# A change to a kernel

A Trainium2 kernel in raw Bass. Each change is traced through the code before it is run; then its result is given, and at the end why.

## The inputs

From the reference program:

~~~python
kernel_name = 'mk_adj_resnorm_d2_adj_r2_282e44'
~~~

The reference program's inputs, by name, type and shape:

~~~text
x: float32 [8, 1024, 128]
adj: float32 [1024, 1024]
L0_gnn_W1: float32 [128, 256]
L0_gnn_W2: float32 [256, 512]
L0_gnn_W3: float32 [512, 128]
L1_gnn_Wg0: float32 [128, 128]
L1_gnn_bg0: float32 [128]
L1_gnn_Wg1: float32 [128, 128]
L1_gnn_bg1: float32 [128]
L1_gnn_Wih: float32 [4, 512, 128]
L1_gnn_Whh: float32 [4, 512, 128]
L1_gnn_bih: float32 [4, 512]
L1_gnn_bhh: float32 [4, 512]
~~~

## The kernel

This version passes the check below. Parts that the changes do not touch are left out, as marked.

~~~python
from collections import namedtuple
from contextlib import ExitStack
import numpy as np
import concourse.bass as bass
import concourse.mybir as mybir
F32 = mybir.dt.float32
F32R = mybir.dt.float32r
I32 = mybir.dt.int32
ALU = mybir.AluOpType
ACT = mybir.ActivationFunctionType
P = 128
BANK = 512
BANKS = 8
HI, LO = 0, 1
EPS = 1e-5
NEWTON = 3
LN_STEPS = 2 + 3 + 3 * NEWTON
SKIPS = 4
GI, GF, GG, GO = range(4)
def build(nc, x, adj_t, w1, w2, w3, wg0, bg0, wg1, bg1, wih_t, whh_t, bih, bhh, out):
    B, N, F = x.shape
    H1, H2 = w1.shape[1], w2.shape[1]
    MT = N // P
    HALVES = N // BANK
    K2, K3 = H1 // P, H2 // P
    PAIRS = B // 2
# ... lines 27 to 29 left out
    with ctx:
        base = (nc.sbuf_base + 63) // 64 * 64
        top = [base]
        def place(nbytes):
            at = top[0]
            top[0] += (nbytes + 63) // 64 * 64
            return at
        def sb(name, shape, dt, at=None):
            size = 4 * int(np.prod(shape[1:]))
            return nc.alloc_sbuf_tensor_at(name, shape, dt, offset=place(size) if at is None else at)
        KB = 1024
# ... lines 41 to 48 left out
        h2 = sb("h2", [P, 2, K3, N], F32R, big_at)
        adj_raw = sb("adj_raw", [P, MT, N], F32, big_at)
        lw = sb("lw", [P, 2, 2 * SKIPS - 1, G4], F32R, big_at)
        rowsum = sb("rowsum", [P, N], F32R, big_at + 28 * KB)
        r2_at = place(16 * KB)
        y2 = sb("y2", [P, 2, K2, N], F32R, r2_at)
        w0_raw = sb("w0_raw", [P, H1 + K2 * H2 + K3 * F], F32, r2_at)
        tile_sum = sb("tile_sum", [P, N], F32, r2_at + 4 * N)
        z = sb("z", [P, 2, N], F32R, r2_at)
        hs_at = r2_at + 8 * KB
        HTW = N + 2
        h0 = sb("h0", [P, 2, N], F32R, hs_at)
        r3_at = place(16 * KB)
        s3 = sb("s3", [P, 2, MT, 2, F], F32R, r3_at)
# ... lines 63 to 65 left out
        w3s = sb("w3s", [P, K3, 2, F], F32R, w0_at + 8 * (H1 + K2 * H2))
# ... lines 67 to 77 left out
        wg_raw = sb("wg_raw", [P, 4, F], F32, wg_raw_at)
        wgs = sb("wgs", [P, 2, 2, F], F32R)
        cross_at = place(2 * KB)
        cross = sb("cross", [P, 2, 2, F], F32, cross_at)
        bparts = sb("bparts", [P, 2, 2, F], F32R, cross_at)
        bias0 = [sb("bias0_a", [P, BANK], F32, cross_at), sb("bias0_b", [P, BANK], F32, wg_raw_at)]
        brow = sb("brow", [P, 2, F], F32R)
        ident_f = sb("ident_f", [P, P], F32)
        ident = sb("ident", [P, P], F32R)
        ones = sb("ones", [P, P], F32R)
        lb_raw = sb("lb_raw", [P, 2, SKIPS * 4], F32)
        lb = sb("lb", [P, SKIPS * 4], F32)
        sel = sb("sel", [P, 4], F32)
        s3full = sb("s3full", [P, 2, F], F32)
        stats = sb("stats", [P, 16, 6], F32)
        mv = sb("mv", [P, 16, 2], F32)
        took_wait = sb("took_wait", [P, 2], F32)
        newton = sb("newton", [P, 3, 16], F32)
        assert top[0] <= nc.sbuf_usable_end
        ps = ctx.enter_context(nc.psum_tensor("ps", [P, BANKS, BANK], F32))
        def sem(name):
            return ctx.enter_context(nc.semaphore(name))
# ... lines 100 to 105 left out
        eye_set = sem("eye_set")
        const_set = sem("const_set")
        own = sem("own")
# ... lines 109 to 113 left out
        a_mm, a_hi, a_lo = sem("a_mm"), sem("a_hi"), sem("a_lo")
# ... lines 115 to 130 left out
        out_ready = sem("out_ready")
        half_ready = sem("half_ready")
        out_done = sem("out_done")
        A1, P1, A2, P2, P3, A3 = HALVES, MT * H1 // BANK, HALVES * K2, HALVES * K3, MT // 2, MT // 2
        A_MM = A1 + P1 + A2 + P2 + P3
        A_LO = A_MM + 1
        A_MM_PAIR, A_LO_PAIR = 2 * A_MM + A3, 2 * A_LO + A3
        A_HI_PAIR = 2 * A_LO
        A_PRE = 1 + MT + 2
        W1_AT = 5
        assert A_MM_PAIR % BANKS == 0
        def a_lo_of(q):
            if q < 0:
                return a_lo_of(q + A_MM_PAIR) - A_LO_PAIR
            if q >= 2 * A_MM:
                return 2 * A_LO + (q - 2 * A_MM) + 1
            j, r = divmod(q, A_MM)
            return j * A_LO + r + 1 + (r >= A1 + P1 + A2)
        LW = 2 * SKIPS - 1
        B_PRE = MT
        ADDED = 7
        B_MM = 8
        GB = 6
        def splits(slot):
            return slot < B - 1
        def b_lo_of(slot, r):
            return r + 1 + (r >= 6 and splits(slot))
        Step = namedtuple("Step", "stream p s w0 nw n back held")
        X, Y, Z = 0, 1, 2
        def step(stream, p, s, w0=0, back=None, nw=None, held=False):
            nw = nw or min(N // p, BANK)
            return Step(stream, p, s, w0, nw, nw + nw % 2, (2 if stream == X else 1) if back is None else back,
                        held)
        def finished_by(item, begun):
            begun.append(item)
            last = len(begun) - item.held
            ended, begun[:] = begun[:last], begun[last:]
            return ended
        SLOT = [step(Y, 1, 0), ("stats", 3), ("adj_x", 0, 0, 8), ("ahead",), step(X, 3, 0),
# ... lines 170 to 175 left out
        DRAIN = [("adj_x", 0, 0, 4), step(Y, 1, 0, held=True), step(X, 3, 0), ("adj_x", 0, 4, 8),
# ... lines 177 to 181 left out
        LAST = [step(Z, 1, 0), step(Y, 3, 1, back=2, held=True), step(Z, 1, 0, BANK),
# ... lines 183 to 190 left out
        SLOTS = B + 1
# ... lines 192 to 219 left out
        def gates_of(s):
            return (GI, GG, GO) if s == 0 else (GI, GG, GF, GO)
        def steps_of(slot):
            return [item for item in items(slot) if isinstance(item, Step)]
        def count(slot, name):
            return sum(item[0] == name for item in items(slot) if not isinstance(item, Step))
        CELL_STEPS = (2, 4)
        PER_SLOT = {
# ... lines 228 to 236 left out
        AHEAD = {k: [sum(f(m) for m in range(n)) for n in range(SLOTS + 1)] for k, f in PER_SLOT.items()}
        LOOP0 = 3
        TURNS = (B - 1 - LOOP0) // 2
        PER_TURN = {k: v[LOOP0 + 2] - v[LOOP0] for k, v in AHEAD.items()}
        assert PER_TURN["gate"] % GB == 0
        FIN_PRE = 2
        def ahead(what, slot, turn, more=0):
            n = AHEAD[what][slot] + more
            return n if turn is None else turn * PER_TURN[what] + n
        def batch_of(slot, turn, back):
            n = slot - back
            return n if turn is None else turn * 2 + n
        def slots(eng, body):
            for slot in range(LOOP0):
                body(slot, None)
            with eng.Fori(0, TURNS) as turn:
                for slot in (LOOP0, LOOP0 + 1):
                    body(slot, turn)
            for slot in range(LOOP0 + 2 * TURNS, SLOTS):
                body(slot, None)
        def before(slot, k, same):
            back, at = 0, k
            while True:
                own_steps = steps_of(slot - back)
                for i in range(at - 1, -1, -1):
                    if same(own_steps[i], back):
                        return sum(len(steps_of(slot - b)) for b in range(1, back + 1)) + k - i
                back += 1
                if slot - back < 1:
                    return None
                at = len(steps_of(slot - back))
        def needs(slot, k):
            u = steps_of(slot)[k]
            if u.s > 0:
                return before(slot, k, lambda v, b: b + v.back == u.back
                              and (v.p, v.s, v.w0) == (u.p, u.s - 1, u.w0))
            if u.p == 1:
                return None
            return before(slot, k, lambda v, b: b + v.back == u.back and (v.p, v.s) == (u.p - 1, u.p - 2))
        def span(u, n=None):
            at = u.w0 % BANK
            return slice(at, at + (n or u.n))
        def h_in(slot, back):
            return ht_last if slot - back == B - 1 else ht[:, :, (slot - back) % 2, :]
        def gates_in(stream):
            return gates_last if stream == Z else gates[:, stream]
        def hstep_in(stream):
            return hstep_last if stream == Z else hstep[:, :, stream]
        def place_before(slot, k):
            u = steps_of(slot)[k]
            return before(slot, k, lambda v, b: v.stream == u.stream and span(v).start < span(u).stop
                          and span(u).start < span(v).stop)
        def columns(u, nw):
            first = u.w0 * u.p + u.s
            return slice(first, first + u.p * (nw - 1) + 1, u.p)
        def loop_slot_steps_match():
            for slot in (LOOP0, LOOP0 + 1):
                for k in range(len(steps_of(slot))):
                    assert needs(slot, k) == needs(slot + 2, k)
        loop_slot_steps_match()
        def whh(p):
            return SKIPS + p - 2
        def f32(ap):
            return ap.bitcast(F32)
# ... lines 301 to 335 left out
        def _(pool):
            nc.gpsimd.memset(ident_f[:], 1.0).then_inc(eye_set, 1)
            pool.wait_ge(eye_set, 1)
            nc.gpsimd.affine_select(out=ident_f[:], in_=ident_f[:], compare_op=ALU.is_equal, fill=0.0,
                                    base=0, pattern=[[-1, P]], channel_multiplier=1).then_inc(eye_set, 1)
        @block.tensor
        def _(pe):
            def product(dst, stat, mov, start, stop):
                pe.matmul(dst, stat(HI), mov(HI), start=start, stop=False)
                pe.matmul(dst, stat(HI), mov(LO), start=False, stop=False)
                return pe.matmul(dst, stat(LO), mov(HI), start=False, stop=stop)
            def adj_by(dst, src, half, m0=0, m1=MT, tile_ready=None):
                for m in range(m0, m1):
                    if tile_ready is not None:
                        tile_ready(m)
                    last = product(dst, lambda i: src(i, m),
                                   lambda i: adj[:, i, m, half * BANK:(half + 1) * BANK], m == 0, m == MT - 1)
                return last
            def pair_products(it, first=False):
                waited = [-A_PRE]
                def lo_reached(n):
                    if n > waited[0]:
                        waited[0] = n
                        pe.wait_ge(a_lo, it * A_LO_PAIR + (A_PRE + n))
                def bank_free(q):
                    lo_reached(a_lo_of(q - BANKS))
                for j in range(2):
# ... lines 363 to 367 left out
                    if first and j == 0:
                        for m in range(MT):
                            lo_reached(1 + (m + 1) + (m >= W1_AT) - A_PRE)
                            for half in range(HALVES):
# ... lines 372 to 374 left out
                                if m == MT - 1:
                                    last.then_inc(a_mm, 1)
                        q += HALVES
                    else:
                        for half in range(HALVES):
                            bank_free(q)
                            adj_by(ps[:, q % BANKS, :], lambda i, m: node[:, i, m * P:(m + 1) * P],
                                   half).then_inc(a_mm, 1)
                            q += 1
                    lo_reached(0)
                    per = BANK // H1
                    for u in range(P1):
                        bank_free(q)
                        lo_reached(a_lo_of(j * A_MM + u * per * P // BANK))
                        for t in range(per):
                            nt = (u * per + t) * P
                            last = product(ps[:, q % BANKS, t * H1:(t + 1) * H1],
                                           lambda i: y1[:, i, nt:nt + P], lambda i: w1s[:, i, :], True, True)
                        last.then_inc(a_mm, 1)
                        q += 1
                    h1_unit = j * A_MM + A1
                    for half in range(HALVES):
                        for k in range(K2):
                            bank_free(q)
                            def h1_ready(m):
                                lo_reached(a_lo_of(h1_unit + m // per))
                            adj_by(ps[:, q % BANKS, :], lambda i, m: h1[:, i, m, k * P:(k + 1) * P], half,
                                   tile_ready=h1_ready if half == 0 and k == 0 else None).then_inc(a_mm, 1)
                            q += 1
                    y2_unit = h1_unit + P1
                    for half in range(HALVES):
                        lo_reached(a_lo_of(y2_unit + (half + 1) * K2 - 1))
                        for g in range(K3):
                            bank_free(q)
                            for k in range(K2):
                                last = product(ps[:, q % BANKS, :], lambda i: w2s[:, i, k, g * P:(g + 1) * P],
                                               lambda i: y2[:, i, k, half * BANK:(half + 1) * BANK],
                                               k == 0, k == K2 - 1)
                            last.then_inc(a_mm, 1)
                            q += 1
                    h2_unit = y2_unit + A2
                    for u in range(P3):
                        bank_free(q)
                        half = u * 2 * P // BANK
                        lo_reached(a_lo_of(h2_unit + (half + 1) * K3 - 1))
                        for t in range(2):
                            nt = (2 * u + t) * P
                            for k in range(K3):
                                pe.matmul(ps[:, q % BANKS, 2 * t * F:(2 * t + 2) * F], h2[:, HI, k, nt:nt + P],
                                          w3s[:, k, :, :].rearrange("p a c -> p (a c)"),
                                          start=(k == 0), stop=False, skip_group_check=True)
                                last = pe.matmul(ps[:, q % BANKS, 2 * t * F:(2 * t + 1) * F],
                                                 h2[:, LO, k, nt:nt + P], w3s[:, k, HI, :],
                                                 start=False, stop=(k == K3 - 1), skip_group_check=True)
                        last.then_inc(a_mm, 1)
                        q += 1
                for m in range(MT):
                    lo_reached(a_lo_of(2 * A_MM - A3 + m // 2))
                    for u in range(A3):
                        if m == 0:
                            bank_free(q + u)
# ... lines 436 to 443 left out
                        if m == MT - 1:
                            last.then_inc(a_mm, 1)
                    if m < MT - 1:
                        last.then_inc(adj_used, 1)
            pair_products(0, first=True)
            with pe.Fori(1, PAIRS) as it:
                pair_products(it)
            def bias_product(dst, stat, mov, start):
                return pe.matmul(dst, stat, mov, start=start, stop=True)
            def pe_slot(slot, turn):
                waited = [-1]
                def lo_reached(n):
                    if n > waited[0]:
                        waited[0] = n
                        pe.wait_ge(b_lo, ahead("lo", slot, turn, B_PRE + n))
                def bank_free(r):
                    if r >= 2:
                        lo_reached(b_lo_of(slot, r - 2))
                    elif slot == 0 and r == 1:
                        pe.wait_ge(a_lo, A_PRE + PAIRS * A_LO_PAIR)
                    elif slot >= 2:
                        pe.wait_ge(fin_add, ahead("fin", slot, turn, FIN_PRE + r - 1))
                def mm_unit(r):
                    return ps[:, GB + r % 2, :]
                if slot == 0:
                    pe.wait_ge(a_lo, A_PRE + PAIRS * A_LO_PAIR - 1)
                if 0 < slot < B:
                    lo_reached(0)
                k, gate, n_fin, begun = 0, 0, 0, False
                for item in items(slot):
                    if isinstance(item, Step) or item[0] == "ahead":
                        u = steps_of(slot)[k]
                        if slot == 1 and k == 0:
                            pe.wait_ge(lw_lo, LW)
                        if u.p == 1:
                            lo_reached(0)
# ... lines 480 to 483 left out
                        def gate_bank(a):
                            return ps[:, (AHEAD["gate"][slot] + gate + a) % GB, 0:u.n]
                        def gate_bank_free(a):
                            n = gate + a + 1 - GB
                            if AHEAD["gate"][slot] + n > 0:
                                pe.wait_ge(gate_act, ahead("gate", slot, turn, n))
                        def h_ready():
                            pe.wait_ge(h_done, ahead("unit", slot, turn, k - reads + 1))
# ... lines 492 to 514 left out
                        def tile_split(m):
                            pe.wait_ge(b_lo, m + 1)
# ... lines 517 to 551 left out
                        def h_tile_ready(m):
                            lo_reached(b_lo_of(slot, 2 + m // 4))
# ... lines 554 to 586 left out
        def _(act):
            def x_hi(batch, done):
                src = xb[:, batch:batch + 1] if isinstance(batch, int) else xb[:, bass.ds(batch, 1)]
                nc.scalar.activation(node[:, HI, :], src.rearrange("p b t c -> p (b t c)"),
                                     ACT.Copy).then_inc(done, 1)
            act.wait_ge(x0_in, 16)
            nc.scalar.activation(node[:, HI, :], xb[:, 0].rearrange("p t c -> p (t c)"),
                                 ACT.Copy).then_inc(a_hi, 1)
            for m in range(MT):
                if m == W1_AT:
                    act.wait_ge(w1_in, 16)
                    nc.scalar.activation(w1s[:, HI, :], w0_raw[:, 0:H1], ACT.Copy).then_inc(a_hi, 1)
                if m % 2:
                    act.wait_ge(adj_in[m], 16)
                    nc.scalar.activation(square[:, m, :], square[:, m, :], ACT.Square).then_inc(sq_act, 1)
                    act.wait_ge(sq_act, m // 2 + 1)
                else:
                    act.wait_ge(sq_done, m // 2 + 1)
                nc.scalar.activation(adj[:, HI, m, :], square[:, m, :], ACT.Copy).then_inc(a_hi, 1)
            act.wait_ge(w0_in, 32)
            nc.scalar.activation(w2s[:, HI, :, :].rearrange("p k g -> p (k g)"), w0_raw[:, H1:H1 + K2 * H2],
                                 ACT.Copy)
            nc.scalar.activation(w3s[:, :, HI, :], w0_raw[:, H1 + K2 * H2:].rearrange("p (k g) -> p k g", k=K3),
                                 ACT.Copy).then_inc(a_hi, 1)
            with act.Fori(0, PAIRS) as it:
                for j in range(2):
                    mm0 = it * A_MM_PAIR + j * A_MM
                    q = 0
                    def hi_part(dst, func):
                        act.wait_ge(a_mm, mm0 + (q + 1))
                        nc.scalar.activation(dst, ps[:, (j * A_MM + q) % BANKS, :], func).then_inc(a_hi, 1)
                    for half in range(HALVES):
                        hi_part(y1[:, HI, half * BANK:(half + 1) * BANK], ACT.Copy)
# ... lines 620 to 623 left out
                    for half in range(HALVES):
                        for k in range(K2):
                            hi_part(y2[:, HI, k, half * BANK:(half + 1) * BANK], ACT.Copy)
                            q += 1
                    act.wait_ge(xr_in, 16 * (B - 1))
                    x_hi((it * 2 + (j + 1)) % B, a_hi)
                    for half in range(HALVES):
                        for g in range(K3):
                            hi_part(h2[:, HI, g, half * BANK:(half + 1) * BANK], ACT.Relu)
                            q += 1
                    for u in range(P3):
                        act.wait_ge(a_mm, mm0 + (q + 1))
                        if u >= 2:
                            act.wait_ge(a_lo, it * A_LO_PAIR + (A_PRE + a_lo_of(j * A_MM + q - 2)))
                        nc.scalar.activation(
                            cross[:, u % 2], ps[:, (j * A_MM + q) % BANKS, :].rearrange(
                                "p (t a c) -> p t a c", t=2, a=2)[:, :, 1, :], ACT.Copy).then_inc(a_hi, 1)
                        q += 1
            for m in range(MT):
                act.wait_ge(adj_in[m], 32)
                if m < MT - 1:
                    act.wait_ge(adj_used, (PAIRS - 1) * (MT - 1) + (m + 1))
                else:
                    act.wait_ge(a_mm, PAIRS * A_MM_PAIR)
                nc.scalar.activation(adj[:, HI, m, :], adj_raw[:, m, :], ACT.Copy).then_inc(b_hi, 1)
            act.wait_ge(acc_step, ADDED - 1)
            nc.scalar.activation(h0[:, HI, :], tile_sum[:], ACT.Copy).then_inc(acc_hi, 1)
            def act_slot(slot, turn):
                def hi_part(r, dst, func):
                    act.wait_ge(b_mm, ahead("mm", slot, turn, r + 1))
                    nc.scalar.activation(dst, ps[:, GB + r % 2, :], func).then_inc(b_hi, 1)
                k, gate, begun, n_ended = 0, 0, [], 0
                for item in items(slot):
                    if isinstance(item, Step):
# ... lines 658 to 660 left out
                        if back is not None:
                            act.wait_ge(h_done, ahead("unit", slot, turn, k - back + 1))
                        for g in gates_of(u.s):
                            act.wait_ge(gate_mm, ahead("gate", slot, turn, gate + 1))
                            col = (u.p - 1) * 4 + g
                            nc.scalar.activation(gates_in(u.stream)[:, g, at],
# ... lines 667 to 671 left out
                        for v in finished_by(u, begun):
                            act.wait_ge(cell_done, ahead("unit", slot, turn, n_ended + 1))
                            work = gates_in(v.stream)[:, :, span(v)]
                            nc.scalar.activation(work[:, GG], work[:, 4], ACT.Tanh).then_inc(tanh_done, 1)
                            n_ended += 1
                        continue
                    if item[0] == "weights":
                        act.wait_ge(lw_in, 16 * 8)
                        act.wait_ge(b_lo, MT)
                        for i in range(LW):
                            nc.scalar.activation(lw[:, HI, i, :], lw_raw[:, i, :], ACT.Copy).then_inc(lw_hi, 1)
# ... lines 683 to 709 left out
        def _(dve):
            def lo_part(dst, src, hi, done):
                nc.vector.tensor_tensor(dst, src, f32(hi), ALU.subtract).then_inc(done, 1)
            def lo_relu(dst, src, hi, done):
                nc.vector.scalar_tensor_tensor(out=dst, in0=src, scalar=0.0, in1=f32(hi), op0=ALU.max,
                                               op1=ALU.subtract).then_inc(done, 1)
            def pick(b, n):
                return slice(b, b + n) if isinstance(b, int) else bass.ds(b, n)
            def x_lo(batch, done):
                src = xb[:, batch:batch + 1] if isinstance(batch, int) else xb[:, bass.ds(batch, 1)]
                lo_part(node[:, LO, :], src.rearrange("p b t c -> p (b t c)"), node[:, HI, :], done)
            def row_stats(groups):
                nc.vector.memset(took_wait[:, 0:1], 0.0)
                for g, rows in groups:
                    last = nc.vector.bn_stats(stats[:, g, :], rows)
                return last
            def group_stats(groups, at, rows_last=None):
                (rows_last or row_stats(groups)).then_inc(ln_step, 1)
                dve.wait_ge(ln_step, at + 1)
                nc.vector.memset(took_wait[:, 1:2], 0.0)
                for g, _ in groups:
                    last = nc.vector.bn_aggr(mv[:, g, :], stats[:, g, :])
                last.then_inc(ln_step, 1)
            def inverse_root(groups, at):
# ... lines 734 to 742 left out
                nc.vector.tensor_scalar(as_int(y), as_int(t), -1.0, float(0x5F3759DF), ALU.mult,
                                        ALU.add).then_inc(ln_step, 1)
                for i in range(NEWTON):
                    dve.wait_ge(ln_step, at + (5 + 3 * i))
# ... lines 747 to 753 left out
            def scale_rows(groups, at, done):
                dve.wait_ge(ln_step, at + LN_STEPS)
                for g, rows in groups:
                    last = nc.vector.tensor_scalar(rows, rows, mv[:, g, 0:1], newton[:, 1, g:g + 1],
                                                   ALU.subtract, ALU.mult)
                last.then_inc(done, 1)
            def square_tile(m):
                dve.wait_ge(adj_in[m], 16)
                nc.vector.tensor_tensor(square[:, m, :], square[:, m, :], square[:, m, :],
                                        ALU.mult).then_inc(sq_done, 1)
            square_tile(0)
            dve.wait_ge(a_hi, 1)
            lo_part(node[:, LO, :], xb[:, 0].rearrange("p t c -> p (t c)"), node[:, HI, :], a_lo)
            for m in range(MT):
                if m % 2 and m + 1 < MT:
                    square_tile(m + 1)
                if m == W1_AT:
                    dve.wait_ge(a_hi, 1 + m + 1)
                    lo_part(w1s[:, LO, :], w0_raw[:, 0:H1], w1s[:, HI, :], a_lo)
                dve.wait_ge(a_hi, 1 + (m + 1) + (m >= W1_AT))
                lo_part(adj[:, LO, m, :], square[:, m, :], adj[:, HI, m, :], a_lo)
            dve.wait_ge(a_hi, A_PRE)
            nc.vector.tensor_tensor(w2s[:, LO, :, :].rearrange("p k g -> p (k g)"), w0_raw[:, H1:H1 + K2 * H2],
                                    f32(w2s[:, HI, :, :]).rearrange("p k g -> p (k g)"), ALU.subtract)
            lo_part(w3s[:, :, LO, :], w0_raw[:, H1 + K2 * H2:].rearrange("p (k g) -> p k g", k=K3),
                    w3s[:, :, HI, :], a_lo)
            A_OWN = 2 * (2 * P3)
            def pair(it, first=False):
                own0 = it * A_OWN + own_pre
                if not first:
                    pair_sums(it - 1)
                    pair_stats(it - 1)
                for j in range(2):
                    hi0 = it * A_HI_PAIR + (A_PRE + j * A_LO)
                    q = 0
                    n_hi = 0
                    def bank():
                        return ps[:, (j * A_MM + q) % BANKS, :]
                    def hi_ready():
                        dve.wait_ge(a_hi, hi0 + (n_hi + 1))
                    for half in range(HALVES):
                        hi_ready()
                        cols = slice(half * BANK, (half + 1) * BANK)
                        lo_part(y1[:, LO, cols], bank(), y1[:, HI, cols], a_lo)
                        q, n_hi = q + 1, n_hi + 1
                        if half == 0 and j == 0 and not first:
                            inverse_root(pair_rows(it - 1), (it - 1) * LN_STEPS)
                    for u in range(P1):
                        hi_ready()
                        lo_relu(h1[:, LO, 2 * u:2 * u + 2, :].rearrange("p t g -> p (t g)"), bank(),
                                h1[:, HI, 2 * u:2 * u + 2, :].rearrange("p t g -> p (t g)"), a_lo)
                        q, n_hi = q + 1, n_hi + 1
                    if j == 0 and not first:
                        scale_rows(pair_rows(it - 1), (it - 1) * LN_STEPS, a_ln)
                    for half in range(HALVES):
                        for k in range(K2):
                            hi_ready()
                            cols = slice(half * BANK, (half + 1) * BANK)
                            lo_part(y2[:, LO, k, cols], bank(), y2[:, HI, k, cols], a_lo)
                            q, n_hi = q + 1, n_hi + 1
                    hi_ready()
                    x_lo((it * 2 + (j + 1)) % B, a_lo)
                    n_hi += 1
                    for half in range(HALVES):
                        for g in range(K3):
                            hi_ready()
                            cols = slice(half * BANK, (half + 1) * BANK)
                            lo_relu(h2[:, LO, g, cols], bank(), h2[:, HI, g, cols], a_lo)
                            q, n_hi = q + 1, n_hi + 1
                    for u in range(P3):
                        own_at = own0 + (j * 2 * P3 + 2 * u)
                        hi_ready()
                        if u > 0:
                            dve.wait_ge(a_lo, it * A_LO_PAIR + (A_PRE + a_lo_of(j * A_MM + q - 1)))
                        nc.vector.tensor_tensor(
                            s3full[:], bank().rearrange("p (t a c) -> p t a c", t=2, a=2)[:, :, 0, :],
                            cross[:, u % 2], ALU.add).then_inc(own, 1)
                        dve.wait_ge(own, own_at + 1)
                        nc.vector.tensor_copy(s3[:, HI, 2 * u:2 * u + 2, j, :], s3full[:]).then_inc(own, 1)
                        dve.wait_ge(own, own_at + 2)
                        lo_part(s3[:, LO, 2 * u:2 * u + 2, j, :], s3full[:],
                                s3[:, HI, 2 * u:2 * u + 2, j, :], a_lo)
                        q, n_hi = q + 1, n_hi + 1
            def pair_sums(it):
                for u in range(A3):
                    q = 2 * A_MM + u
                    dve.wait_ge(a_mm, it * A_MM_PAIR + (q + 1))
                    rows = xb[:, pick(it * 2, 2), 2 * u:2 * u + 2, :]
                    nc.vector.tensor_tensor(rows, rows, ps[:, q % BANKS, :].rearrange(
                        "p (t j c) -> p j t c", t=2, j=2), ALU.add).then_inc(a_lo, 1)
            def pair_rows(it):
                return [(MT * j + t, xb[:, pick(it * 2 + j, 1), t, :].rearrange("p b c -> p (b c)"))
                        for j in range(2) for t in range(MT)]
            def pair_stats(it):
                dve.wait_ge(a_lo, it * A_LO_PAIR + (A_PRE + A_LO_PAIR))
                group_stats(pair_rows(it), it * LN_STEPS)
            own_pre = 0
            pair(0, first=True)
            nc.vector.memset(sel[:], 0.0).then_inc(own, 1)
            dve.wait_ge(own, A_OWN + 1)
            for row, col in ((0, 0), (32, 0), (64, 1), (0, 2), (64, 2), (32, 3)):
                nc.vector.memset(sel[row:row + 1, col:col + 1], 1.0)
            dve.wait_ge(lw_in, 16 * 8)
            nc.vector.tensor_tensor(lb[:], lb_raw[:, 0, :], lb_raw[:, 1, :], ALU.add)
            nc.vector.tensor_copy(wgs[:, HI, :, :], wg_raw[:, 0:2, :])
            nc.vector.tensor_copy(bparts[:, HI, :, :], wg_raw[:, 2:4, :]).then_inc(own, 1)
            dve.wait_ge(own, A_OWN + 2)
            nc.vector.tensor_tensor(wgs[:, LO, :, :], wg_raw[:, 0:2, :], f32(wgs[:, HI, :, :]), ALU.subtract)
            nc.vector.tensor_tensor(bparts[:, LO, :, :], wg_raw[:, 2:4, :], f32(bparts[:, HI, :, :]),
                                    ALU.subtract)
            nc.vector.tensor_scalar(brow[:], f32(bparts[:, HI, :, :]), sel[:, 2:3], None,
                                    ALU.mult).then_inc(own, 1)
            dve.wait_ge(own, A_OWN + 3)
            nc.vector.scalar_tensor_tensor(out=brow[:].rearrange("p a c -> p (a c)"),
                                           in0=f32(bparts[:, LO, :, :]).rearrange("p a c -> p (a c)"),
                                           scalar=sel[:, 3:4], in1=f32(brow[:]).rearrange("p a c -> p (a c)"),
                                           op0=ALU.mult, op1=ALU.add)
            dve.wait_ge(eye_set, 2)
            nc.vector.tensor_copy(ident[:], ident_f[:]).then_inc(own, 1)
            dve.wait_ge(own, A_OWN + 4)
            nc.vector.memset(ident_f[:], 1.0).then_inc(own, 1)
            dve.wait_ge(own, A_OWN + 5)
            nc.vector.tensor_copy(ones[:], ident_f[:]).then_inc(const_set, 1)
            own_pre = 5
            with dve.Fori(1, PAIRS) as it:
                pair(it)
            for m in range(MT):
                for n in range(1 if m == 0 else m + 2, min(m + 3, ADDED)):
# ... lines 882 to 884 left out
                    nc.vector.tensor_tensor(tile_sum[:], adj_raw[:, 0, :] if n == 1 else tile_sum[:],
                                            adj_raw[:, n, :], ALU.add).then_inc(acc_step, 1)
                if m == MT - 1:
                    pair_sums(PAIRS - 1)
                dve.wait_ge(b_hi, m + 1)
                lo_part(adj[:, LO, m, :], adj_raw[:, m, :], adj[:, HI, m, :], b_lo)
            dve.wait_ge(acc_hi, 1)
            lo_part(h0[:, LO, :], tile_sum[:], h0[:, HI, :], acc_lo)
            own_pre += PAIRS * A_OWN
            for i in (HI, LO):
                nc.vector.memset(f32(ht[:, i, :, N:HTW]), 0.0).then_inc(fin_add, 1)
            dve.wait_ge(acc_lo, 1)
            def dve_slot(slot, turn):
                def hi_ready(n):
                    dve.wait_ge(b_hi, ahead("lo", slot, turn, B_PRE + n))
                gate, n_cell, n_fin, n_norm, begun, n_ended = 0, 0, 0, 0, [], 0
                def in_place(u, g, n=None):
                    return gates_in(u.stream)[:, g, span(u, n)]
                def step_reached(n):
                    dve.wait_ge(cell_step, ahead("cell", slot, turn, n))
                for item in items(slot):
                    if isinstance(item, Step):
                        u = item
                        def work(g):
                            return in_place(u, g)
# ... lines 910 to 914 left out
                        else:
# ... lines 916 to 919 left out
                            step_reached(n_cell)
                            nc.vector.tensor_tensor(work(4), work(GI), work(GF), ALU.add).then_inc(cell_done, 1)
                        gate += len(gates_of(u.s))
                        for v in finished_by(u, begun):
# ... lines 924 to 926 left out
                            else:
                                n = v.n
                                to = hstep_in(v.stream)[:, :, span(v)]
                            dve.wait_ge(tanh_done, ahead("unit", slot, turn, n_ended + 1))
                            h = in_place(v, GO, n)
                            nc.vector.tensor_tensor(h, h, in_place(v, GG, n), ALU.mult).then_inc(cell_step, 1)
# ... lines 933 to 1010 left out
def kernel(x, adj, L0_gnn_W1, L0_gnn_W2, L0_gnn_W3, L1_gnn_Wg0, L1_gnn_bg0, L1_gnn_Wg1, L1_gnn_bg1,
# ... lines 1012 to 1014 left out
    def rows(b):
        return np.broadcast_to(b, (P, b.shape[0]))
    def per_feature(b):
        return np.asarray(b).reshape(SKIPS, 4, P).transpose(2, 0, 1).reshape(P, SKIPS * 4)
# ... lines 1019 to 1027 left out
    for name, a in host.items():
        a = np.ascontiguousarray(a)
        arrays[f"in_{name}"] = a
        args.append(nc.dram_tensor(f"in_{name}", a.shape, mybir.dt.from_np(a.dtype), kind="ExternalInput").ap())
    out = nc.dram_tensor("out_0", tuple(np.shape(x)), F32, kind="ExternalOutput").ap()
# ... lines 1033 to 1036 left out
~~~

## The check

Each version is built for the chip and then run in the instruction-level simulator with its race detector on. The run must end, and the outputs must be finite and agree with the reference within bounds. A version can fail by a data race, a semaphore race, a deadlock, NaN or inf, wrong values, a read of memory that it has not written, or a refusal by the build. The simulator fills memory that was never written with NaN and refuses most reads of bytes that still belong to an earlier tile.

## Change 1, to the kernel above

~~~diff
--- before.py
+++ after.py
@@ -52,6 +52,7 @@
         rowsum = sb("rowsum", [P, N], F32R, big_at + 28 * KB)
         r2_at = place(16 * KB)
         y2 = sb("y2", [P, 2, K2, N], F32R, r2_at)
+        s3t = sb("s3t", [P, N], F32, r2_at)
         w0_raw = sb("w0_raw", [P, H1 + K2 * H2 + K3 * F], F32, r2_at)
         tile_sum = sb("tile_sum", [P, N], F32, r2_at + 4 * N)
         z = sb("z", [P, 2, N], F32R, r2_at)
@@ -78,7 +79,6 @@
         wg_raw = sb("wg_raw", [P, 4, F], F32, wg_raw_at)
         wgs = sb("wgs", [P, 2, 2, F], F32R)
         cross_at = place(2 * KB)
-        cross = sb("cross", [P, 2, 2, F], F32, cross_at)
         bparts = sb("bparts", [P, 2, 2, F], F32R, cross_at)
         bias0 = [sb("bias0_a", [P, BANK], F32, cross_at), sb("bias0_b", [P, BANK], F32, wg_raw_at)]
         brow = sb("brow", [P, 2, F], F32R)
@@ -88,7 +88,6 @@
         lb_raw = sb("lb_raw", [P, 2, SKIPS * 4], F32)
         lb = sb("lb", [P, SKIPS * 4], F32)
         sel = sb("sel", [P, 4], F32)
-        s3full = sb("s3full", [P, 2, F], F32)
         stats = sb("stats", [P, 16, 6], F32)
         mv = sb("mv", [P, 16, 2], F32)
         took_wait = sb("took_wait", [P, 2], F32)
@@ -131,13 +130,20 @@
         out_ready = sem("out_ready")
         half_ready = sem("half_ready")
         out_done = sem("out_done")
-        A1, P1, A2, P2, P3, A3 = HALVES, MT * H1 // BANK, HALVES * K2, HALVES * K3, MT // 2, MT // 2
+        A1, P1, A2, P2, P3, A3 = HALVES, MT * H1 // BANK, HALVES * K2, HALVES * K3, 2 * HALVES, MT // 2
         A_MM = A1 + P1 + A2 + P2 + P3
         A_LO = A_MM + 1
         A_MM_PAIR, A_LO_PAIR = 2 * A_MM + A3, 2 * A_LO + A3
-        A_HI_PAIR = 2 * A_LO
+        A_HI = A_LO - HALVES
+        A_HI_PAIR = 2 * A_HI
         A_PRE = 1 + MT + 2
         W1_AT = 5
+        H2_UNIT, S3_UNIT, TURNED = 0, 1, 2
+        TAIL_UNITS = ([(H2_UNIT, 0, g) for g in range(K3)] + [(H2_UNIT, 1, 0), (H2_UNIT, 1, 1), (S3_UNIT, 0, 0), (H2_UNIT, 1, 2), (H2_UNIT, 1, 3),
+                      (TURNED, 0, 0), (S3_UNIT, 1, 0), (TURNED, 1, 0)])
+        assert K3 == 4 and len(TAIL_UNITS) == P2 + P3
+        def tail_unit(j, *unit):
+            return j * A_MM + A1 + P1 + A2 + TAIL_UNITS.index(unit)
         assert A_MM_PAIR % BANKS == 0
         def a_lo_of(q):
             if q < 0:
@@ -402,34 +408,37 @@
                                    tile_ready=h1_ready if half == 0 and k == 0 else None).then_inc(a_mm, 1)
                             q += 1
                     y2_unit = h1_unit + P1
-                    for half in range(HALVES):
-                        lo_reached(a_lo_of(y2_unit + (half + 1) * K2 - 1))
-                        for g in range(K3):
+                    def turn_half(half):
+                        q = tail_unit(j, TURNED, half, 0)
+                        bank_free(q)
+                        lo_reached(a_lo_of(tail_unit(j, S3_UNIT, half, 0)))
+                        for t in range(4):
+                            nt = (4 * half + t) * P
+                            last = pe.transpose(ps[:, q % BANKS, t * F:(t + 1) * F], s3t[:, nt:nt + P], ident_f[:])
+                        last.then_inc(a_mm, 1)
+                    for what, half, g in TAIL_UNITS:
+                        cols = slice(half * BANK, (half + 1) * BANK)
+                        if what == H2_UNIT:
                             bank_free(q)
+                            lo_reached(a_lo_of(y2_unit + (half + 1) * K2 - 1))
                             for k in range(K2):
                                 last = product(ps[:, q % BANKS, :], lambda i: w2s[:, i, k, g * P:(g + 1) * P],
-                                               lambda i: y2[:, i, k, half * BANK:(half + 1) * BANK],
-                                               k == 0, k == K2 - 1)
+                                               lambda i: y2[:, i, k, cols], k == 0, k == K2 - 1)
                             last.then_inc(a_mm, 1)
-                            q += 1
-                    h2_unit = y2_unit + A2
-                    for u in range(P3):
-                        bank_free(q)
-                        half = u * 2 * P // BANK
-                        lo_reached(a_lo_of(h2_unit + (half + 1) * K3 - 1))
-                        for t in range(2):
-                            nt = (2 * u + t) * P
+                        elif what == S3_UNIT:
+                            bank_free(q)
+                            lo_reached(a_lo_of(tail_unit(j, H2_UNIT, half, K3 - 1)))
                             for k in range(K3):
-                                pe.matmul(ps[:, q % BANKS, 2 * t * F:(2 * t + 2) * F], h2[:, HI, k, nt:nt + P],
-                                          w3s[:, k, :, :].rearrange("p a c -> p (a c)"),
-                                          start=(k == 0), stop=False, skip_group_check=True)
-                                last = pe.matmul(ps[:, q % BANKS, 2 * t * F:(2 * t + 1) * F],
-                                                 h2[:, LO, k, nt:nt + P], w3s[:, k, HI, :],
-                                                 start=False, stop=(k == K3 - 1), skip_group_check=True)
-                        last.then_inc(a_mm, 1)
+                                last = product(ps[:, q % BANKS, :], lambda i: w3s[:, k, i, :],
+                                               lambda i: h2[:, i, k, cols], k == 0, k == K3 - 1)
+                            last.then_inc(a_mm, 1)
+                        elif (j, half) != (1, 1):
+                            turn_half(half)
                         q += 1
                 for m in range(MT):
-                    lo_reached(a_lo_of(2 * A_MM - A3 + m // 2))
+                    if m == 1:
+                        turn_half(1)
+                    lo_reached(a_lo_of(tail_unit(1, TURNED, m // 4, 0)))
                     for u in range(A3):
                         if m == 0:
                             bank_free(q + u)
@@ -445,6 +454,7 @@
                             last.then_inc(a_mm, 1)
                     if m < MT - 1:
                         last.then_inc(adj_used, 1)
+            pe.wait_ge(eye_set, 2)
             pair_products(0, first=True)
             with pe.Fori(1, PAIRS) as it:
                 pair_products(it)
@@ -627,17 +637,15 @@
                             q += 1
                     act.wait_ge(xr_in, 16 * (B - 1))
                     x_hi((it * 2 + (j + 1)) % B, a_hi)
-                    for half in range(HALVES):
-                        for g in range(K3):
-                            hi_part(h2[:, HI, g, half * BANK:(half + 1) * BANK], ACT.Relu)
-                            q += 1
-                    for u in range(P3):
-                        act.wait_ge(a_mm, mm0 + (q + 1))
-                        if u >= 2:
-                            act.wait_ge(a_lo, it * A_LO_PAIR + (A_PRE + a_lo_of(j * A_MM + q - 2)))
-                        nc.scalar.activation(
-                            cross[:, u % 2], ps[:, (j * A_MM + q) % BANKS, :].rearrange(
-                                "p (t a c) -> p t a c", t=2, a=2)[:, :, 1, :], ACT.Copy).then_inc(a_hi, 1)
+                    for what, half, g in TAIL_UNITS:
+                        cols = slice(half * BANK, (half + 1) * BANK)
+                        if what == H2_UNIT:
+                            hi_part(h2[:, HI, g, cols], ACT.Relu)
+                        elif what == TURNED:
+                            act.wait_ge(a_mm, mm0 + (q + 1))
+                            nc.scalar.activation(
+                                s3[:, HI, 4 * half:4 * half + 4, j, :], ps[:, (j * A_MM + q) % BANKS, :].rearrange(
+                                    "p (t c) -> p t c", t=4), ACT.Copy).then_inc(a_hi, 1)
                         q += 1
             for m in range(MT):
                 act.wait_ge(adj_in[m], 32)
@@ -777,14 +785,12 @@
                                     f32(w2s[:, HI, :, :]).rearrange("p k g -> p (k g)"), ALU.subtract)
             lo_part(w3s[:, :, LO, :], w0_raw[:, H1 + K2 * H2:].rearrange("p (k g) -> p k g", k=K3),
                     w3s[:, :, HI, :], a_lo)
-            A_OWN = 2 * (2 * P3)
             def pair(it, first=False):
-                own0 = it * A_OWN + own_pre
                 if not first:
                     pair_sums(it - 1)
                     pair_stats(it - 1)
                 for j in range(2):
-                    hi0 = it * A_HI_PAIR + (A_PRE + j * A_LO)
+                    hi0 = it * A_HI_PAIR + (A_PRE + j * A_HI)
                     q = 0
                     n_hi = 0
                     def bank():
@@ -814,25 +820,20 @@
                     hi_ready()
                     x_lo((it * 2 + (j + 1)) % B, a_lo)
                     n_hi += 1
-                    for half in range(HALVES):
-                        for g in range(K3):
+                    for what, half, g in TAIL_UNITS:
+                        cols = slice(half * BANK, (half + 1) * BANK)
+                        if what == H2_UNIT:
                             hi_ready()
-                            cols = slice(half * BANK, (half + 1) * BANK)
                             lo_relu(h2[:, LO, g, cols], bank(), h2[:, HI, g, cols], a_lo)
-                            q, n_hi = q + 1, n_hi + 1
-                    for u in range(P3):
-                        own_at = own0 + (j * 2 * P3 + 2 * u)
-                        hi_ready()
-                        if u > 0:
-                            dve.wait_ge(a_lo, it * A_LO_PAIR + (A_PRE + a_lo_of(j * A_MM + q - 1)))
-                        nc.vector.tensor_tensor(
-                            s3full[:], bank().rearrange("p (t a c) -> p t a c", t=2, a=2)[:, :, 0, :],
-                            cross[:, u % 2], ALU.add).then_inc(own, 1)
-                        dve.wait_ge(own, own_at + 1)
-                        nc.vector.tensor_copy(s3[:, HI, 2 * u:2 * u + 2, j, :], s3full[:]).then_inc(own, 1)
-                        dve.wait_ge(own, own_at + 2)
-                        lo_part(s3[:, LO, 2 * u:2 * u + 2, j, :], s3full[:],
-                                s3[:, HI, 2 * u:2 * u + 2, j, :], a_lo)
+                        elif what == S3_UNIT:
+                            dve.wait_ge(a_mm, it * A_MM_PAIR + (j * A_MM + q + 1))
+                            nc.vector.tensor_copy(s3t[:, cols], bank()).then_inc(a_lo, 1)
+                            n_hi -= 1
+                        else:
+                            hi_ready()
+                            hi = s3[:, HI, 4 * half:4 * half + 4, j, :]
+                            lo_part(s3[:, LO, 4 * half:4 * half + 4, j, :], bank().rearrange("p (t c) -> p t c", t=4),
+                                    hi, a_lo)
                         q, n_hi = q + 1, n_hi + 1
             def pair_sums(it):
                 for u in range(A3):
@@ -847,34 +848,31 @@
             def pair_stats(it):
                 dve.wait_ge(a_lo, it * A_LO_PAIR + (A_PRE + A_LO_PAIR))
                 group_stats(pair_rows(it), it * LN_STEPS)
-            own_pre = 0
             pair(0, first=True)
             nc.vector.memset(sel[:], 0.0).then_inc(own, 1)
-            dve.wait_ge(own, A_OWN + 1)
+            dve.wait_ge(own, 1)
             for row, col in ((0, 0), (32, 0), (64, 1), (0, 2), (64, 2), (32, 3)):
                 nc.vector.memset(sel[row:row + 1, col:col + 1], 1.0)
             dve.wait_ge(lw_in, 16 * 8)
             nc.vector.tensor_tensor(lb[:], lb_raw[:, 0, :], lb_raw[:, 1, :], ALU.add)
             nc.vector.tensor_copy(wgs[:, HI, :, :], wg_raw[:, 0:2, :])
             nc.vector.tensor_copy(bparts[:, HI, :, :], wg_raw[:, 2:4, :]).then_inc(own, 1)
-            dve.wait_ge(own, A_OWN + 2)
+            dve.wait_ge(own, 2)
             nc.vector.tensor_tensor(wgs[:, LO, :, :], wg_raw[:, 0:2, :], f32(wgs[:, HI, :, :]), ALU.subtract)
             nc.vector.tensor_tensor(bparts[:, LO, :, :], wg_raw[:, 2:4, :], f32(bparts[:, HI, :, :]),
                                     ALU.subtract)
             nc.vector.tensor_scalar(brow[:], f32(bparts[:, HI, :, :]), sel[:, 2:3], None,
                                     ALU.mult).then_inc(own, 1)
-            dve.wait_ge(own, A_OWN + 3)
+            dve.wait_ge(own, 3)
             nc.vector.scalar_tensor_tensor(out=brow[:].rearrange("p a c -> p (a c)"),
                                            in0=f32(bparts[:, LO, :, :]).rearrange("p a c -> p (a c)"),
                                            scalar=sel[:, 3:4], in1=f32(brow[:]).rearrange("p a c -> p (a c)"),
                                            op0=ALU.mult, op1=ALU.add)
             dve.wait_ge(eye_set, 2)
             nc.vector.tensor_copy(ident[:], ident_f[:]).then_inc(own, 1)
-            dve.wait_ge(own, A_OWN + 4)
-            nc.vector.memset(ident_f[:], 1.0).then_inc(own, 1)
-            dve.wait_ge(own, A_OWN + 5)
-            nc.vector.tensor_copy(ones[:], ident_f[:]).then_inc(const_set, 1)
-            own_pre = 5
+            dve.wait_ge(own, 4)
+            nc.vector.memset(f32(ones[:]), 1.0).then_inc(const_set, 1)
+            own_pre = 4
             with dve.Fori(1, PAIRS) as it:
                 pair(it)
             for m in range(MT):
@@ -890,7 +888,6 @@
                 lo_part(adj[:, LO, m, :], adj_raw[:, m, :], adj[:, HI, m, :], b_lo)
             dve.wait_ge(acc_hi, 1)
             lo_part(h0[:, LO, :], tile_sum[:], h0[:, HI, :], acc_lo)
-            own_pre += PAIRS * A_OWN
             for i in (HI, LO):
                 nc.vector.memset(f32(ht[:, i, :, N:HTW]), 0.0).then_inc(fin_add, 1)
             dve.wait_ge(acc_lo, 1)
~~~

### Trace

1. The diff in order.
- SBUF: adds `s3t` [P, N] F32 at `r2_at`; drops `cross` and `s3full`.
- Constants: `P3 = 2 * HALVES`, `A_HI = A_LO - HALVES`, `TAIL_UNITS`, `tail_unit`.
- PE: the tail runs through `TAIL_UNITS`, with W3 stationary. `turn_half` transposes `s3t` with `ident_f`. For j = 1 the second turn moves to m == 1. `eye_set` is waited on first.
- ACT: ReLU for H2 units, copy to `s3` HI for TURNED, nothing for S3.
- DVE: new tail, new `hi0`, and `own` waits down to 1..4. `ones` is set by memset through `f32`, and `ident_f` is no longer overwritten.

2. Sizes. `node` holds MT*F = N columns, so F = 128. `tile_sum` and `z` fit N = 1024, giving MT = 8 and HALVES = 2. The assert gives K3 = 4, and H1 = 256 (K2 = 2) fits `y2` in 16 KB. Then A1, P1, A2, P2, P3, A3 = 2, 4, 4, 8, 4, 4. A_MM = 22, A_LO = 23, A_MM_PAIR = 48, A_LO_PAIR = 50. P3 stays at 4, and 48 % 8 == 0 holds. `TAIL_UNITS` has 4 + 2 + 1 + 2 + 3 = 12 entries, equal to P2 + P3. Unit positions r: H2(0,0..3) 10..13, H2(1,0..1) 14..15, S3(0) 16, H2(1,2..3) 17..18, T(0) 19, S3(1) 20, T(1) 21.

3. Does `a_hi` still count correctly? Per j: y1 2, h1 4, y2 4, x 1, h2 8, turned 2, total 21 = A_HI = 23 - 2. On DVE an S3 unit does `n_hi -= 1` and then adds 1, so the next `hi_ready()` asks for the next ACT increment. T(0): before it come 11 + 8 = 19, so it waits for `hi0 + 20`, which is ACT's T(0) copy. T(1) waits for 21. The next j starts at `A_PRE + 21`. Closed.

4. Does `a_lo` still match `a_lo_of`? DVE posts one increment for every H2, S3 and TURNED unit, in unit order, and `x_lo` posts the extra one before r = 10. That is 23 per j and 4 per pair from `pair_sums`, 50 in all. Closed.

5. Does `a_mm` survive the moved T(1)? For j = 1 the tail skips T(1) while `q += 1` still runs, so q reaches 44. At m == 0 the A3 matmuls go to banks 44..47 % 8 = 4..7 without an increment. At m == 1 `turn_half(1)` has its own local q = 22 + 21 = 43, bank 3, and posts increment 44. The A3 increments 45..48 come only at m == MT - 1. ACT waits for 22 + 21 + 1 = 44. The order is kept. The closure j is still 1 after the loop.

6. Can the waits form a cycle?
- PE at m = 0 needs a_lo of q = 41, T(0). DVE needs ACT's copy, and ACT needs a_mm 42, posted in the tail.
- At m = 1 PE needs a_lo of 42: DVE's copy needs only a_mm 43, also posted.
- m = 4 needs a_lo of 43, posted after the turn at m == 1.
- In the tail, S3(0) needs r = 13, T(0) needs r = 16, S3(1) needs r = 18, T(1) with j = 0 needs r = 20, all earlier.
No cycle.

7. PSUM. Apart from the two A1 units of the first pair's j = 0, each unit's write is preceded by `bank_free(q)`, i.e. a_lo of q - 8. For H2 and TURNED, DVE reads after ACT through `a_hi`; for S3 only DVE reads. T(1) of j = 1 waits for q = 35. The next pair's q = 3 (bank 3) waits for `a_lo_of(-5)`, which is a_lo of 43 less 50: the T(1) read. At m == 1 banks 4..7 hold open sums, and the transposes touch only bank 3. The Trainium skill's PSUM page says a starting write clears bits in its own bank only, and that four 128x128 transposes packed in a bank are fine, as nothing accumulates. Closed.

8. Does `s3t` overwrite live `y2`? `s3t` is bytes 0..4095 of r2, i.e. `y2[:, HI, 0, :]`. S3(0) writes columns 0..511 after a_mm reaches r = 16, and the readers of that half, H2(0,*), are r 10..13. H2(1,2..3) read columns 512..1023 only. S3(1) writes those after a_mm of r = 20, past the last H2 at 18. The tensor engine page states that matmuls complete in program order, so the counts cover them. DVE's own reads of `y2` HI came before the a_lo that PE waited for.

9. Does ACT's next `y2` write hit an unread `s3t`? Its `hi_part` waits for a_mm of an A2 unit of the next j or pair, after both turns on PE, the deferred one included. `tile_sum` begins at 4*N = 4096, just past `s3t`; DVE reaches it after its own T(1) subtraction anyway. `w0_raw` also overlaps, but its reads end before `A_PRE`, which PE awaits by `lo_reached(0)`. Closed.

10. `s3` itself. `s3[:, HI, 4*half:4*half+4, j, :]` is [P, 4, F], as is the bank view. The write waits for a later a_mm than the previous pair's A3 increments. The final product reads tiles 0..3 after T(0) of j = 1 and 4..7 after T(1), by `tail_unit(1, TURNED, m // 4, 0)`; j = 0 units are earlier still. Its matmul lines are left out.

11. Arithmetic. The stationary `w3s[:, k, i, :]` against `h2[:, i, k, cols]` gives [F, 512], summed over four k, with hi*hi, hi*lo and lo*hi. The transpose of each 128 columns gives node rows by feature, in slot t of the bank, matching tile 4*half + t. HI and then PSUM minus HI split it. The values agree with the old `cross` sum.

12. Operand rules. The transpose takes F32 data, F32 `ident_f` and F32 PSUM, [128, 128] each. DVE's subtraction has one PSUM input, and no Pool op touches PSUM. `ident_f` is awaited by `pe.wait_ge(eye_set, 2)` and now stays an identity, which turns in later pairs need: the removed memset would have spoiled them.

13. `own` and constants. Increments: sel 1, bparts 2, brow 3, ident 4; the waits match, and `own_pre = 4` equals the total with no per-pair additions. `const_set` follows `own` 4, so `ident` is covered. `nc.vector.memset(f32(ones[:]), 1.0)` writes an F32R tensor through an F32 view. Would a build check want a rounded producer? `memset(f32(ht[:, i, :, N:HTW]), 0.0)` has this form, but that does not prove PE reads those bytes, so a small risk stays.

14. Unseen waits. The DMA lines that refill `adj_raw` over `h2` are left out. `h2` is last read at q = 42 now, against 43 before, so a threshold on a_mm set for the old last reader would still cover it. SBUF shrinks by 3 KB.

15. Weighing. No fault was found. The riskiest access is DVE's `s3t` write over `y2` HI; it is closed by `dve.wait_ge(a_mm, it * A_MM_PAIR + (j * A_MM + q + 1))` together with the order of `TAIL_UNITS`. What remains is the `ones` view and left-out lines. The forecast is a pass.

Verdict before the run: it passes the check (chance of passing: 86 in 100).

### Result

The version passed the check. It also gave the right result on a Trainium2 chip.

## Why change 1 passed

A near version failed with a data race:

~~~text
PsumBankConflict: PSUM bank conflict (core 0): Activation READ(ps) and the earlier DVE READ(ps) both use PSUM bank 0, partitions 0-31, and nothing orders them: the earlier instruction is DVE instruction #34 and engine Activation is only synchronized with DVE instructions through #31.
Prior Instruction I-5554 : DVE TensorCopy wait:S[a_mm]>=17 out=[dt.float32@s3t_60_set+256:[[1024, 128], [1, 256]]] in=[dt.float32@ps_set+256:[[4096, 128], [1, 256]]]  update:S[a_lo]++1
[cut]
~~~

From that version to this one:

~~~diff
--- before.py
+++ after.py
@@ -135,5 +135,6 @@
         A_LO = A_MM + 1
         A_MM_PAIR, A_LO_PAIR = 2 * A_MM + A3, 2 * A_LO + A3
-        A_HI_PAIR = 2 * A_LO
+        A_HI = A_LO - HALVES
+        A_HI_PAIR = 2 * A_HI
         A_PRE = 1 + MT + 2
         W1_AT = 5
@@ -411,7 +412,5 @@
                         q = tail_unit(j, TURNED, half, 0)
                         bank_free(q)
-                        evicted = a_lo_of(tail_unit(j, S3_UNIT, half, 0))
-                        pe.wait_ge(a_hi, it * A_HI_PAIR + (A_PRE + evicted))
-                        lo_reached(evicted)
+                        lo_reached(a_lo_of(tail_unit(j, S3_UNIT, half, 0)))
                         for t in range(4):
                             nt = (4 * half + t) * P
@@ -643,9 +642,5 @@
                         if what == H2_UNIT:
                             hi_part(h2[:, HI, g, cols], ACT.Relu)
-                        elif what == S3_UNIT:
-                            act.wait_ge(a_mm, mm0 + (q + 1))
-                            nc.scalar.activation(s3t[:, half * BANK:half * BANK + BANK // 2],
-                                                 ps[:, (j * A_MM + q) % BANKS, 0:BANK // 2], ACT.Copy).then_inc(a_hi, 1)
-                        else:
+                        elif what == TURNED:
                             act.wait_ge(a_mm, mm0 + (q + 1))
                             nc.scalar.activation(
@@ -796,5 +791,5 @@
                     pair_stats(it - 1)
                 for j in range(2):
-                    hi0 = it * A_HI_PAIR + (A_PRE + j * A_LO)
+                    hi0 = it * A_HI_PAIR + (A_PRE + j * A_HI)
                     q = 0
                     n_hi = 0
@@ -833,6 +828,6 @@
                         elif what == S3_UNIT:
                             dve.wait_ge(a_mm, it * A_MM_PAIR + (j * A_MM + q + 1))
-                            nc.vector.tensor_copy(s3t[:, half * BANK + BANK // 2:(half + 1) * BANK],
-                                                  bank()[:, BANK // 2:]).then_inc(a_lo, 1)
+                            nc.vector.tensor_copy(s3t[:, cols], bank()).then_inc(a_lo, 1)
+                            n_hi -= 1
                         else:
                             hi_ready()
~~~

An S3 unit's bank could most easily have broken: in the near version two engines emptied it. For pair 0, j = 0, `S3_UNIT` of half 0 is q = 16, bank 16 % 8 = 0. There `act.wait_ge(a_mm, mm0 + (q + 1))` and the DVE wait both need `a_mm` 17. PE's increment releases both engines and orders neither against the other. The message prints the DVE half, `wait:S[a_mm]>=17`, writing `s3t_60_set+256` from `ps_set+256`. The Activation side is cut, so it is likely the copy from `0:BANK // 2`.

The rule comes from the message and from the Trainium skill's PSUM page: two engines on one bank and quadrant collide, even read against read and at disjoint columns. Here both agree.

In this version ACT has no S3 branch, only `elif what == TURNED:`. DVE alone runs `nc.vector.tensor_copy(s3t[:, cols], bank())`. H2 and TURNED banks still have two readers, but `hi_ready()` puts DVE after ACT's `a_hi` increment. `n_hi -= 1` cancels the common `n_hi + 1`, since ACT posts nothing for S3. T(0) therefore waits for `hi0` + 20, ACT's twentieth increment. PE reuses a bank only after DVE's `a_lo`. The near version was not run on a chip as far as is printed.

The trace in hindsight. The forecast was right. Step 7 decided it with "for S3 only DVE reads", beside step 3's count of 21 `a_hi` increments per j; together they cover the near version's fault. Step 14 is false in "SBUF shrinks by 3 KB": `cross` sat at `cross_at`, whose `place(2 * KB)` stays, so only `s3full`, 2 * 128 * 4 = 1024 bytes, is freed. The pass settles step 13's doubt about `f32(ones[:])` for this build, and step 14's unseen `adj_raw` refill for the checked run; that step rested on left-out lines. Step 10 left the final product's matmul lines unseen.

To carry over. When the emptying of a PSUM bank is rearranged between ACT and DVE, list every reader of each unit and find the semaphore that orders them; a shared wait on the matmul count orders neither, even at disjoint columns.
